# A change to a kernel

A Trainium2 kernel in raw Bass. Each change is traced through the code before it is run; then its result is given, and at the end why.

## The inputs

The reference program's inputs, by name, type and shape:

~~~text
x: float32 [6250, 128]
src: int32 [100000]
dst: int32 [100000]
edge_attr_32: float32 [100000, 32]
edge_weight: float32 [100000]
L0_gnn_W1: float32 [128, 128]
L0_gnn_b1: float32 [128]
L0_gnn_W2: float32 [128, 1]
L0_gnn_b2: float32 [1]
L0_gnn_W4: float32 [128, 128]
L0_gnn_b4: float32 [128]
L1_gnn_W0: float32 [128, 128]
L1_gnn_b0: float32 [128]
L1_gnn_W1: float32 [128, 128]
L1_gnn_b1: float32 [128]
L1_gnn_attention: float32 [2, 4, 32]
L1_gnn_scale: float32 [2, 4, 32]
L1_gnn_offset: float32 [2, 4, 32]
L2_gnn_Wq: float32 [128, 128]
L2_gnn_bq: float32 [128]
L2_gnn_Wk: float32 [128, 128]
L2_gnn_bk: float32 [128]
L2_gnn_Wv: float32 [128, 128]
L2_gnn_bv: float32 [128]
L2_gnn_We: float32 [32, 8]
L2_gnn_be: float32 [8]
L2_gnn_Wo: float32 [128, 128]
L2_gnn_bo: float32 [128]
L2_gnn_ln1_g: float32 [128]
L2_gnn_ln1_b: float32 [128]
L2_gnn_W1: float32 [128, 512]
L2_gnn_b1: float32 [512]
L2_gnn_W2: float32 [512, 128]
L2_gnn_b2: float32 [128]
L2_gnn_ln2_g: float32 [128]
L2_gnn_ln2_b: float32 [128]
L3_gnn_W1: float32 [128, 128]
L3_gnn_a_src1: float32 [4, 32]
L3_gnn_a_dst1: float32 [4, 32]
L3_gnn_b1: float32 [128]
L3_gnn_W2: float32 [128, 128]
L3_gnn_a_src2: float32 [4, 32]
L3_gnn_a_dst2: float32 [4, 32]
L3_gnn_b2: float32 [128]
~~~

## The kernel

This version passes the check below. Parts that the changes do not touch are left out, as marked.

~~~python
import concourse.bass as bass
from concourse import mybir
from contextlib import ExitStack
F32 = mybir.dt.float32
I32 = mybir.dt.int32
BF16 = mybir.dt.bfloat16
ALU = mybir.AluOpType
ACT = mybir.ActivationFunctionType
AX = mybir.AxisListType
N = 6250
E = 100000
D = 128
P = 128
CH = 784
EP = P * CH
B = 14
NG = CH // B
IT = NG // 2
# ... lines 19 to 21 left out
KG = NB // KB
# ... lines 23 to 29 left out
ROW = 132
ITEM = 138
TURN = {0: 0, 2: 1, 3: 2, 4: 3}
HEADS = [1, 4, 8, 4, 4]
HD1 = [129, 33, 17, 33, 33]
FW = [h * d for h, d in zip(HEADS, HD1)]
GW = [256, 136, 264, 136, 136]
VO = [128, 0, 128, 0, 0]
SW = [129, 136, 144, 136, 136]
ZW = [ROW, ROW, ROW, 4, 4]
GMAX, SMAX = max(GW), max(SW)
# ... lines 41 to 44 left out
class Steps:
    def __init__(self, sem, start=0):
        self.sem, self.count = sem, start
    def add(self, by=1):
        self.count += by
    def value(self):
        return self.count
def build(nc, a, out):
    with ExitStack() as ctx:
        def sb(name, shape, dt=F32):
            return ctx.enter_context(nc.sbuf_tensor(name, shape, dt))
        def sem(name):
            return ctx.enter_context(nc.semaphore(name))
# ... lines 58 to 72 left out
        dstf = sb("dstf", [P, 2, B, ROW])
        sums = sb("sums", [P, 2 * B * SMAX])
        msg = sb("msg", [P, B * max(FW)])
# ... lines 76 to 79 left out
        cont = sb("cont", [P, CH])
# ... lines 81 to 111 left out
        df = sb("df", [P, 8 * (B + 1)])
# ... lines 113 to 117 left out
        fixr = sb("fixr", [P, SMAX])
        fixm = sb("fixm", [P, 4, 8])
        fixk = sb("fixk", [P, 16])
        zrow = sb("zrow", [P, ROW])
# ... lines 122 to 130 left out
        zsts = [rows[:, o + k * KB * ROW:o + (k + 1) * KB * ROW] for k in range(ZS)]
# ... lines 132 to 135 left out
        dflat = dstf[:, :, :, :].rearrange("p s b d -> p (s b d)")
        hT = dflat[:, 0:4 * KB * P].rearrange("p (c n) -> p c n", c=4)
        sflat = small[:, :, :].rearrange("p a b -> p (a b)")
# ... lines 139 to 142 left out
        def hot(tile, at, w):
            half = B * w // 2
            return tile[:, at:at + half].bitcast(BF16).rearrange("p (b w) -> p b w", b=B)
        def hot_turned(tile, at, w):
            half = B * w // 2
            return tile[:, at:at + half].bitcast(BF16).rearrange("p (w b) -> p w b", b=B)
# ... lines 149 to 157 left out
        ex = df
# ... lines 159 to 174 left out
        lowT = msg[0:LB, 0:7 * P // 2].bitcast(BF16).rearrange("r (b c) -> r b c", b=7)
        zeros = sums[:, 0:B * ROW]
# ... lines 177 to 203 left out
        lows = [hot(msg, s * ntile // 2, P) for s in range(2)]
# ... lines 205 to 213 left out
        psA = ctx.enter_context(nc.psum_tensor("psA", [P, 4096], F32))
        psMf = psA[:, 0:2048]
        psM = psMf.rearrange("p (a b) -> p a b", b=512)
        psT = psA[:, 2048:3072]
        psX = psA[:, 3072:4096]
        msgp = psA[:, 0:B * max(FW)]
        gated = psA[:, 2 * D:(B + 2) * D]
        exq = psA[:, B * max(FW):B * max(FW) + 8 * (B + 1)]
# ... lines 222 to 227 stand in the diff
        seenf = psA[:, seen_at:seen_at + CH]
        seen = seenf.rearrange("p (w b) -> p w b", b=16)
        earlier = psA[:, seen_at + CH:seen_at + CH + P]
        nodep = psA[:, seen_at + CH + P:seen_at + CH + P + 1]
        lowg = psA[:, seen_at + CH + P + 1:seen_at + CH + P + 1 + 7 * B]
        RANKS = [(0, 10, 3072), (10, B, 3584)]
        cells = psA[:, 3968:3968 + NB]
        dcells = psM[:, 3, 0:NB]
        AR = 11
        msg_at = [j * ROW for j in range(AR)] + [1536 + j * ROW for j in range(B - AR)]
        w2p = psA[:, 2048 + B * D:2048 + B * D + D]
# ... lines 239 to 254 left out
        attr_ready = sem("attr_ready")
        sort_open = sem("sort_open")
        payload_ready = sem("payload_ready")
        held_copied = sem("held_copied")
        ones_ready = sem("ones_ready")
        keys_in = sem("keys_in")
        sorted_landed = [sem(f"sorted_landed{k}") for k in range(3)]
        sorted_used = sem("sorted_used")
# ... lines 263 to 268 stand in the diff
        zeroed = sem("zeroed")
        slim_zeroed = sem("slim_zeroed")
        zero_tile = sem("zero_tile")
        pool_const = sem("pool_const")
        consts = sem("consts")
        ends_ready = sem("ends_ready")
        endsT_ready = sem("endsT_ready")
        ends_copied = sem("ends_copied")
# ... lines 277 to 315 left out
        dve_step = sem("dve_step")
# ... lines 317 to 319 left out
        dst_landed = [sem(f"dst_landed{s}") for s in range(2)]
        dst_used = sem("dst_used")
# ... lines 322 to 326 left out
        scores_ready = sem("scores_ready")
        weights_ready = sem("weights_ready")
        sums_ready = sem("sums_ready")
        sums_saved = [sem(f"sums_saved{s}") for s in range(2)]
# ... lines 331 to 366 left out
        n_stage = sem("n_stage")
# ... lines 368 to 374 left out
        zfirst_in = sem("zfirst_in")
# ... lines 376 to 379 left out
        def grp(it):
            return bass.ds(it * KB, KB)
# ... lines 382 to 398 left out
        def _(sp):
            for q, by in ((rows_used, 2), (sums_saved[0], 16), (sums_saved[1], 16),
                          (dst_used, 2), (attr_turned, 2), (attr_copied, 1), (ebias_done, 1), (ebias_kept, 1),
# ... lines 402 to 441 left out
            wide = spread_wide.rearrange("(p c) d -> p c d", c=CH)
            for g in range(NG):
                sp.dma_start(wide[:, g * B:(g + 1) * B, :].rearrange("p b d -> p (b d)"), zeros).then_inc(zeroed, 16)
# ... lines 445 to 450 left out
            sp.dma_start(states_by_width[129][EP:EP + 1, :], sflat[0:1, 0:129]).then_inc(empty_rows, 16)
            sp.dma_start(states_by_width[144][EP:EP + 1, :], sflat[0:1, 0:144]).then_inc(empty_rows, 16)
            sp.dma_start(states_by_width[136][EP:EP + 1, :], sflat[0:1, 144:280]).then_inc(empty_rows, 16)
# ... lines 454 to 475 left out
            for ph in range(6):
                if ph < 5:
                    for g in range(KG if ph else 0):
                        sp.wait_ge(n_stage, KG * ph + g + 1)
# ... lines 480 to 482 left out
                        sp.dma_start(dst_table[ph].rearrange("(b p) w -> p b w", p=P)[:, grp(g), :],
                                     zslot(ph, g)[:, 0:KB * ZW[ph]].rearrange("p (b w) -> p b w", b=KB)).then_inc(dtab_saved, 16)
                else:
                    for g in range(KG - 1):
                        sp.wait_ge(n_stage, KG * ph + g + 1)
                        sp.dma_start(out[0:(NB - 1) * P, :].rearrange("(b p) w -> p b w", p=P)[:, grp(g), :],
                                     X[:, grp(g), :]).then_inc(outp, 16)
                    sp.wait_ge(n_stage, KG * 6)
# ... lines 491 to 504 left out
                view = spread[ph].rearrange("(p c) d -> p c d", c=CH)
# ... lines 506 to 509 left out
                if ZW[ph] == 4:
                    sp.dma_start(dflat[:, 0:CH * 4], view.rearrange("p c d -> p (c d)")).then_inc(slim_in, 16)
                if ZW[ph] == ROW:
                    for g in range(NG):
                        sp.wait_ge(dst_used, g + 1 + ph * NG)
                        sp.dma_start(dstf[:, g % 2, :, :].rearrange("p b d -> p (b d)"),
                                     view[:, g * B:(g + 1) * B, :].rearrange("p b d -> p (b d)")).then_inc(dst_landed[g % 2], 16)
# ... lines 517 to 521 left out
                if ph == 1:
                    for s in range(2):
                        sp.wait_ge(sort_out[s], 16 * B * IT)
# ... lines 525 to 536 left out
        def _(pool):
# ... lines 538 to 574 left out
            def spread_rows(ph, g):
                pool.wait_ge(n_stage, KG * ph + g + 1)
# ... lines 577 to 581 left out
            for ph in range(6):
# ... lines 583 to 587 left out
                ahead = 4 if ph == 3 else 3
# ... lines 589 to 601 left out
                pool.indirect_dma_start(zrow[:, 0:ZW[ph]], None, dst_table[ph][:, :],
                                        bass.IndirectOffsetOnAxis(ap=fixi[:, 0:1], axis=0)).then_inc(zfirst_in, 16)
# ... lines 604 to 616 left out
                else:
                    pool.wait_ge(tab_saved, 16 * KG * (TURN[ph] + 1))
                    for it in range(IT):
                        for s in range(2):
                            g = it * 2 + s
                            pool.wait_ge(idx_staged, g + (1 + TURN[ph] * (NG + 2)))
                            pool.wait_ge(rows_used, g + (1 + TURN[ph] * NG))
# ... lines 624 to 629 left out
                    for s in range(2):
                        pool.wait_ge(sums_saved[s], 16 + 16 * IT * (TURN[ph] + 1))
# ... lines 632 to 636 left out
                pool.indirect_dma_start(states[ph][:, :], bass.IndirectOffsetOnAxis(ap=fixi[:, k:k + 1], axis=0),
                                        fixr[:, 0:SW[ph]], None).then_inc(fix_out, 16)
                pool.wait_ge(fix_out, 16 * (ph + 1))
        @block.tensor
        def _(pe):
# ... lines 642 to 655 left out
            pe.matmul(dcells, ident[:, :], zrow[:, 0:NB], start=False, stop=True, skip_group_check=True).then_inc(dhist_done, 1)
# ... lines 657 to 716 left out
            for ph in range(5):
                def turn_x(tile, ready, count):
# ... lines 719 to 721 left out
                    pe.wait_ge(n_xT, xt.value())
                def project(k):
                    if k >= 3:
                        pe.wait_ge(n_stage, KG * ph + k - 2)
# ... lines 726 to 731 left out
                def table_rows(k):
# ... lines 733 to 735 left out
                    if k:
                        pe.wait_ge(n_stage, KG * ph + k)
# ... lines 738 to 741 left out
                if ph == 3:
                    pe.wait_ge(bias3f_ready, 1)
                    project(0)
                    for k in range(KG):
                        turn_x(x1s[k % 2], x1_ready, k + 1)
                        for i in range(8):
                            if i >= 2:
                                gel.add()
                                pe.wait_ge(n_gelu, gel.value())
# ... lines 751 to 759 left out
                        pe.wait_ge(n_gelu, gel.value())
# ... lines 761 to 767 left out
                for g in range(KG if ph != 3 else 0):
                    free = KG * ph + g
                    if ph == 1:
                        if g:
                            pe.wait_ge(n_evict, g)
                        else:
                            pe.wait_ge(bias3_ready, 1)
                            pe.wait_ge(n_stage, KG)
                        for b in range(KB):
                            pe.matmul(mm256[:, b, :], onesb[:, :], bias3[:, :], start=b % 2 == 0, stop=False, skip_group_check=True)
                    if ph:
                        x.add()
                        pe.wait_ge(n_x, x.value())
                    turn(KB, lambda b: t1[:, b, 0:D] if ph else X[:, g * KB + b, :]).then_inc(n_t, 1)
                    xt.add()
                    pe.wait_ge(n_xT, xt.value())
                    w = 256 if ph < 3 else 136
                    if free and ph != 1:
                        pe.wait_ge(n_stage, free)
# ... lines 787 to 797 left out
                if ph == 1:
# ... lines 799 to 803 left out
                    for it in range(IT):
                        for s in range(2):
                            g = it * 2 + s
                            pe.wait_ge(attr_landed[s], it * 48 + 48)
# ... lines 808 to 819 left out
                H, F, d1 = HEADS[ph], FW[ph], HD1[ph]
                last = sums[:, (B + B - 1) * SW[ph]:2 * B * SW[ph]]
                pe.wait_ge(sums_ready, NG * (ph + 1))
                if ph == 0:
                    pe.matmul(psX[:, 0:F], chains[0][:, :], last[:, 0:F], start=True, stop=True).then_inc(st_carry, 1)
# ... lines 825 to 840 left out
        def _(act):
# ... lines 842 to 854 left out
            def save_first_tables(g):
                act.wait_ge(n_stage, g + 1)
                act.dma_start(table[0].rearrange("(b p) w -> p b w", p=P)[:, grp(g), :],
                              stage[:, 0:KB * GW[0]].rearrange("p (b w) -> p b w", b=KB)).then_inc(tab_saved, 16)
                act.dma_start(dst_table[0].rearrange("(b p) w -> p b w", p=P)[:, grp(g), :],
                              zslot(0, g)[:, 0:KB * ZW[0]].rearrange("p (b w) -> p b w", b=KB)).then_inc(dtab_saved, 16)
            act.wait_ge(endsT_ready, 1)
            act.activation(endT, psX[0:NB, 128:128 + P], ACT.Copy).then_inc(ends_copied, 1)
            def low_digits():
                act.wait_ge(lowT_done, 1)
                act.activation(lowT[:, 0:4, :].rearrange("r b c -> r (b c)"), psT[0:LB, 0:512], ACT.Copy)
                act.activation(lowT[:, 4:7, :].rearrange("r b c -> r (b c)"), psT[0:LB, 512:7 * P], ACT.Copy).then_inc(lowT_copied, 1)
            def source_ends():
                act.wait_ge(ends1_T, 1)
                act.wait_ge(ends_saved, 16)
                act.activation(endT, psT[0:NB, 0:P], ACT.Copy).then_inc(ends1_copied, 1)
            def payloads():
# ... lines 872 to 874 left out
                for g in range(NG):
                    s, ce = g % 2, slice(g * B, (g + 1) * B)
                    act.wait_ge(dst_used, 2 + NG + g + 1)
# ... lines 878 to 881 left out
                    act.activation(payload[:, s, :, ROW:ROW + 4], heldS[:, :, D:ROW], ACT.Copy).then_inc(held_copied, 1)
                    act.activation(payload[:, s, :, ITEM - 2], ew[:, ce], ACT.Copy)
                    act.activation(payload[:, s, :, ITEM - 1], src[:, ce], ACT.Copy).then_inc(payload_ready, 1)
            def sorted_pass():
                n = 4 * (B + 1)
                def exponentials(g):
                    act.wait_ge(scores_ready, NG + g + 1)
                    act.activation(exqs[g % 2], df[:, 0:n], ACT.Exp).then_inc(weights_ready, 1)
                def scale_tail(g):
                    act.wait_ge(weighed, g + 1)
                    for j in range(AR, B):
                        for h in range(4):
                            w = h * (B + 1) + j + 1
                            m = act.activation(psA[:, msg_at[j] + 33 * h:msg_at[j] + 33 * (h + 1)], srows[g % 3][:, j + 1, 33 * h:33 * (h + 1)],
                                               ACT.Copy, scale=exqs[g % 2][:, w:w + 1])
                    m.then_inc(tail_scaled, 1)
                exponentials(0)
                for g in range(NG):
                    scale_tail(g)
                    act.wait_ge(attr_turned, g + 3)
                    act.activation(attrT[:, 0:3 * P], psT[:, 0:3 * P], ACT.Copy)
                    act.activation(attrT[0:64, 3 * P:4 * P], psT[0:64, 3 * P:4 * P], ACT.Copy).then_inc(attr_copied, 1)
# ... lines 904 to 909 left out
            t = Steps(n_t)
            aq = Steps(n_act)
            ff = Steps(n_ff)
            for ph in range(6):
                def turned(how=ACT.Copy):
                    t.add()
                    act.wait_ge(n_t, t.value())
                    act.activation(xT[:, 0:512], psT[:, 0:512], how)
                    act.activation(xT[:, 512:KB * P], psT[:, 512:KB * P], how).then_inc(n_xT, 1)
                def exponentials(g):
                    act.wait_ge(exp_asked, KG * (ph - 4) + g + 1)
                    act.activation(small[:, 4 - 2 * (g % 2), 0:56], small[:, 3 - 3 * (g % 2), 0:56], ACT.Exp).then_inc(exp_done, 1)
                def call(o_ap, i_ap, f, **kw):
                    aq.add()
                    act.wait_ge(n_act, aq.value())
# ... lines 925 to 944 left out
                def evict(g):
                    act.wait_ge(n_mm, KG + g + 1)
                    z3 = zslot(1, g)[:, 0:KB * ROW].rearrange("p (b w) -> p b w", b=KB)
# ... lines 948 to 953 left out
                    act.activation(msg[:, 0:KB * D].rearrange("p (b d) -> p b d", d=D), mm256[:, :, 0:D], ACT.Relu).then_inc(n_evict, 1)
                def normed(g):
# ... lines 956 to 958 left out
                    m.then_inc(n_stage, 1)
                def features(g):
# ... lines 961 to 967 left out
                    if ph == 4:
# ... lines 969 to 971 left out
                        act.wait_ge(n_stage, KG * ph + g + 1)
                        act.activation(aux[:, grp(g), 0:D], mm256[:, :, 0:D], ACT.Copy).then_inc(own_kept, 1)
# ... lines 974 to 981 left out
                    if ph in (1, 2):
                        act.activation(X[:, grp(g), :], t1[:, :, 0:D], ACT.Copy).then_inc(n_kept, 1)
                def keep(g):
                    turned()
                    act.activation(X[:, grp(g), :], yq, ACT.Copy).then_inc(n_kept, 1)
                if ph == 3:
                    turned()
                    inner(0)
                    for k in range(KG):
                        turned()
                        for i in range(8):
# ... lines 993 to 995 left out
                            act.wait_ge(n_ff, ff.value())
# ... lines 997 to 1023 left out
                if ph == 5:
                    normed(KG - 1)
                    continue
                H, d1, F, W = HEADS[ph], HD1[ph], FW[ph], SW[ph]
                if ph == 1:
                    payloads()
                    sorted_pass()
                else:
                    act.wait_ge(rows_used, 2 + TURN[ph] * NG)
                    for s in range(2):
                        act.activation(idx[:, s, :], src[:, s * B:(s + 1) * B], ACT.Copy).then_inc(idx_staged, 1)
# ... lines 1035 to 1047 stand in the diff
                            act.wait_ge(weights_ready, g + 1)
                            for j in range(B):
                                at = (s * B + j) * GW[0] + D
                                m = act.activation(gated[:, j * D:(j + 1) * D], rows[:, at:at + D], ACT.Copy, scale=wt[:, s, j:j + 1])
                                if j in MSG_PARTS[:-1]:
                                    m.then_inc(msg_ready, 1)
# ... lines 1054 to 1060 stand in the diff
                            m = act.activation(S3[:, :, F:F + H].rearrange("p b h -> p h b"), mx3[:, :, 1:B + 1], ACT.Copy)
                            if g < NG - 1:
                                act.activation(sc3[:, :, 0], mx3[:, :, B], ACT.Copy)
                                m = act.activation(nf3[:, :, 1:B + 1], cont[:, (g + 1) * B:(g + 2) * B].unsqueeze(1).to_broadcast([P, H, B]),
                                                   ACT.Copy, scale=BIG, bias=-BIG)
                            m.then_inc(next_ready, 1)
                        act.wait_ge(rows_used, g + (3 + TURN[ph] * NG))
                        act.activation(idx[:, s, :], src[:, bass.ds((g + 2) * B, B)], ACT.Copy).then_inc(idx_staged, 1)
                        act.wait_ge(sums_ready, g + (1 + ph * NG))
                        if ph >= 3:
# ... lines 1071 to 1077 stand in the diff
                                      sums[:, s * B * W:(s + 1) * B * W]).then_inc(sums_saved[s], 16)
                if ph == 0:
                    source_ends()
                    continue
                act.wait_ge(st_diff, ph)
                act.activation(dflat[:, 1024:1024 + H * P], dflat[:, 1024:1024 + H * P], ACT.Exp).then_inc(st_exp, 1)
                act.wait_ge(st_turn, ph)
                for k in range(H // 4):
                    m = act.activation(dflat[:, 2048 + k * 512:2048 + (k + 1) * 512], psM[:, 2 + k, :], ACT.Copy)
                m.then_inc(st_copy, 1)
                act.wait_ge(fix_pair, ph)
                act.activation(fixm[:, 2:4, 0:H], fixm[:, 0:2, 0:H], ACT.Exp).then_inc(fix_exp, 1)
        @block.vector
        def _(dve):
            st = Steps(dve_step)
            def link(ins):
                ins.then_inc(dve_step, 1)
                st.add()
                dve.wait_ge(dve_step, st.value())
            def note(ins):
                ins.then_inc(dve_step, 1)
                st.add()
            def tell(ins, steps):
                ins.then_inc(steps.sem, 1)
                steps.add()
                dve.wait_ge(steps.sem, steps.value())
            def tt(o_, a_, b_, op):
                return dve.tensor_tensor(o_, a_, b_, op)
# ... lines 1106 to 1115 left out
            link(dve.memset(zrow[:, :], 0.0))
# ... lines 1117 to 1119 left out
            link(dve.memset(sflat[:, 0:280], 0.0))
            link(dve.memset(sflat[:, 136:144], -BIG))
            dve.memset(sflat[:, 276:280], -BIG).then_inc(consts, 1)
# ... lines 1123 to 1127 left out
            link(dve.tensor_copy(numbers, colf[:, :].unsqueeze(2).to_broadcast([P, P, B])))
# ... lines 1129 to 1134 left out
            for g in range(NG):
                s, ce = g % 2, slice(g * B, (g + 1) * B)
                dve.wait_ge(dhist_used, g + 1)
                tt(dhotL[s], dlowb[:, ce].unsqueeze(1).to_broadcast([P, P, B]), numbers, ALU.is_equal)
                tt(dhotH[s], dhighb[:, ce].unsqueeze(1).to_broadcast([P, NB, B]), numbers[:, 0:NB, :], ALU.is_equal).then_inc(dhist_ready, 1)
# ... lines 1140 to 1165 left out
            def first_edges():
# ... lines 1167 to 1171 left out
                link(tt(cont[:, 1:CH], dstF[:, 1:CH], dstF[:, 0:CH - 1], ALU.is_equal))
# ... lines 1173 to 1178 left out
            def fold_weights():
                for p, (ks, kd) in ((3, ("L3_gnn_a_src1", "L3_gnn_a_dst1")), (4, ("L3_gnn_a_src2", "L3_gnn_a_dst2"))):
                    for k, name in enumerate((ks, kd)):
                        link(tt(fixr[:, 0:D], WA[p][:, 0:D], bias[:, bb(name), :], ALU.mult))
                        link(red(WA[p][:, D + 4 * k:D + 4 * k + 4], fixr[:, 0:D].rearrange("p (h d) -> p h d", h=4)))
            def mark_sources(g):
                ce = slice(g * B, (g + 1) * B)
                tt(hotS, lowb[:, ce].unsqueeze(1).to_broadcast([P, P, B]), numbers, ALU.is_equal)
                tt(hotSH, highb[:, ce].unsqueeze(1).to_broadcast([P, NB, B]), numbers[:, 0:NB, :], ALU.is_equal).then_inc(hist_ready, 1)
# ... lines 1188 to 1228 left out
            def hold_row(holds, g, j):
                if j:
                    dve.wait_ge(hold_step, holds.value())
                elif g:
                    dve.wait_ge(held_copied, g)
                    dve.wait_ge(dst_landed[g % 2], 16 + 16 * IT + 16 * (g // 2))
# ... lines 1235 to 1241 left out
                else:
                    m.then_inc(dst_used, 1)
            def build(g):
# ... lines 1245 to 1251 left out
                dve.wait_ge(dve_step, st.value())
                link(tt(same[s], lows[s], lowg[:, g % 7 * B:(g % 7 + 1) * B].unsqueeze(2).to_broadcast([P, B, P]), ALU.is_equal))
                tt(same[s], same[s], earlier.unsqueeze(1).to_broadcast([P, B, P]), ALU.mult).then_inc(built, 1)
                dve.wait_ge(built, g + 3)
            def place_edges(holds, g):
# ... lines 1257 to 1273 left out
                dve.wait_ge(dve_step, st.value())
# ... lines 1275 to 1277 left out
                dve.wait_ge(dve_step, st.value())
# ... lines 1279 to 1285 left out
            def sort_edges():
                holds = Steps(hold_step, (B - 1) * NG)
                dve.memset(payload[:, :, :, 0:ROW].rearrange("p s b (h d) -> p (s b) h d", d=33)[:, :, :, 32:33], 1.0).then_inc(ones_ready, 1)
# ... lines 1289 to 1296 left out
                dve.wait_ge(zfirst_in, 32)
                dve.wait_ge(dst_landed[0], 16 + 16 * IT)
                for j in range(B):
                    hold_row(holds, 0, j)
                dve.wait_ge(dst_used, 2 + NG + 1)
                for g in range(NG):
                    place_edges(holds, g)
                    dve.wait_ge(dst_used, 2 + NG + min(g + 2, NG))
# ... lines 1305 to 1308 left out
            for g in range(M0):
# ... lines 1310 to 1313 left out
                tt(dhotH[s], highb[:, ce].unsqueeze(1).to_broadcast([P, NB, B]), numbers[:, 0:NB, :], ALU.is_equal).then_inc(hist_ready, 1)
# ... lines 1315 to 1334 left out
            def h4(ap, h):
                return ap.rearrange("p b (h d) -> p b h d", h=h)
            def sm(k, h):
                return small[:, k, 0:KB * h].rearrange("p (b h) -> p b h", h=h)
            def ask(ins):
# ... lines 1340 to 1342 left out
                dve.wait_ge(n_actd, ad.value())
# ... lines 1344 to 1357 left out
            def take_spread():
                ad.add()
                dve.wait_ge(n_actd, ad.value())
# ... lines 1361 to 1376 left out
            def sorted_pass():
                H, d1, F, W = 4, 33, ROW, 136
# ... lines 1379 to 1382 left out
                def hb(ap):
                    return ap[:, 0:n].rearrange("p (h b) -> p h b", h=H)
# ... lines 1385 to 1387 left out
                def fronted():
                    dve.wait_ge(front_step, fs.value())
# ... lines 1390 to 1410 left out
                def below_max(g):
                    fronted()
                    tt(df[:, 0:n], sc[:, 0:n], mx[:, 0:n], ALU.subtract).then_inc(scores_ready, 1)
                def keep_max(g):
                    S3 = ssums[g % 3].rearrange("p (b w) -> p b w", w=W)
# ... lines 1416 to 1418 left out
                def weigh(g):
                    e3x = hb(exqs[g % 2])[:, :, 1:B + 1]
                    dve.wait_ge(weights_ready, NG + g + 1)
                    tt(e3x, e3x, srows[g % 3][:, 1:B + 1, ITEM - 2].unsqueeze(1).to_broadcast([P, H, B]), ALU.mult).then_inc(weighed, 1)
                def messages(g):
                    eq = hb(exqs[g % 2])
                    Sp = ssums[(g - 1) % 3][:, (B - 1) * W:B * W]
# ... lines 1426 to 1428 left out
                    tt(msgp[:, 0:AR * F].rearrange("p (b h d) -> p b h d", b=AR, h=H), h4(srows[g % 3][:, 1:AR + 1, 0:F], H),
                       eq[:, :, 1:AR + 1].rearrange("p h b -> p b h").unsqueeze(3).to_broadcast([P, AR, H, d1]), ALU.mult).then_inc(sorted_used, 1)
# ... lines 1431 to 1434 left out
                def add_row(g, j):
                    S3 = ssums[g % 3].rearrange("p (b w) -> p b w", w=W)
                    if j:
                        dve.wait_ge(acc_step, accs.value())
# ... lines 1439 to 1447 left out
                def edge_bias(g):
                    dve.wait_ge(ebias_done, g + 2)
                    tt(e3[:, :, g * B:(g + 1) * B], psX[:, 0:8 * B].rearrange("p (b h) -> p h b", h=8),
                       beb[:, :].unsqueeze(2).to_broadcast([P, 8, B]), ALU.add).then_inc(ebias_kept, 1)
# ... lines 1452 to 1509 left out
            for ph in range(6):
# ... lines 1511 to 1519 left out
                if ph > 0:
                    H, d1, F = HEADS[ph - 1], HD1[ph - 1], FW[ph - 1]
# ... lines 1522 to 1529 left out
                def inner(g):
                    x1 = x1s[g % 2]
                    mm.add()
                    dve.wait_ge(n_mm, mm.value())
                    tell(tt(x1, mmO, X[:, grp(g), :], ALU.add), pr)
                    spread_of(x1)
                def outer_first(g):
                    dve.wait_ge(x1_ready, g + 1)
                    dve.wait_ge(n_kept, kp.value())
                    link(tt(yq, x1s[g % 2], bcol("L2_gnn_ln1_g"), ALU.mult))
                    ff2.add()
                    dve.wait_ge(n_ff2, ff2.value())
# ... lines 1542 to 1558 left out
                def features(g, first=False):
                    Xg = X[:, grp(g), :]
                    Ag = aux[:, grp(g), 0:D]
                    if not first and ph < 5:
                        dve.wait_ge(n_t, tn.value())
                    if ph in (1, 2) and not first or ph in (2, 4) and first:
                        dve.wait_ge(n_kept, kp.value())
# ... lines 1566 to 1570 left out
                    if ph == 1:
                        link(tt(f1, Xg, R[:, :, D:D + 1].to_broadcast([P, KB, D]), ALU.mult))
                        tell(tt(f1, f1, R[:, :, 0:D], ALU.subtract), usd)
                        link(tt(f1, f1, Ag, ALU.add))
                        centre(f1)
                    if ph == 2:
                        Rh = h4(R[:, :, 0:F], 4)
                        link(ts(sm(2, 4), Rh[:, :, :, 32], 1e-10, ALU.max))
                        link(dve.reciprocal(sm(2, 4), sm(2, 4)))
                        tell(tt(h4(f1, 4), Rh[:, :, :, 0:32], sm(2, 4).unsqueeze(3).to_broadcast([P, KB, 4, 32]), ALU.mult), usd)
# ... lines 1581 to 1585 left out
                    if ph in (4, 5):
                        Rh = h4(R[:, :, 0:F], 4)
# ... lines 1588 to 1596 left out
                        link(tt(pair, pair, small[:, 6, 0:28].unsqueeze(1).to_broadcast([P, 2, 28]), ALU.mult))
                        if ph == 5 and g >= 2:
                            dve.wait_ge(n_stage, KG * 5 + g - 1)
                        tell(tt(h4(mix, 4), Rh[:, :, :, 0:32], e1.unsqueeze(3).to_broadcast([P, KB, 4, 32]), ALU.mult), usd)
                        if ph == 5 and g:
                            take_spread()
                        link(tt(h4(f2, 4), h4(Ag, 4), e2.unsqueeze(3).to_broadcast([P, KB, 4, 32]), ALU.mult))
                        link(tt(mix, mix, f2, ALU.add))
                        if ph == 4:
                            tell(tt(mix, mix, bcol("L3_gnn_b1"), ALU.add), x)
# ... lines 1607 to 1613 left out
                def tables(g):
                    Ag = aux[:, grp(g), 0:D]
                    mm.add()
                    dve.wait_ge(n_evict, g + 1) if ph == 1 else dve.wait_ge(n_mm, mm.value())
                    if g and ph != 1:
                        dve.wait_ge(tab_saved, 16 * (KG * TURN[ph] + g))
                    z3 = zslot(ph, g)[:, 0:KB * ZW[ph]].rearrange("p (b w) -> p b w", b=KB)
# ... lines 1621 to 1628 left out
                    if ph == 0:
# ... lines 1630 to 1633 left out
                        tell(tt(z3[:, :, 0:D], m1, bcol("L0_gnn_b1"), ALU.add), stg)
                        link(tt(Ag, Ag, indeg[:, grp(g)].unsqueeze(2).to_broadcast([P, KB, D]), ALU.mult))
                        link(tt(Ag, Ag, X[:, grp(g), :], ALU.add))
                    if ph == 1:
                        link(tt(f2, z3[:, :, 0:D], bcol("att"), ALU.mult))
                        link(red(sm(2, 4), h4(f2, 4)))
                        tell(stt(z3[:, :, D:ROW], sm(2, 4), 0.2, sm(2, 4), ALU.mult, ALU.max), stg)
                        norm(f3, f2, 4, f3)
                        link(tt(f3, f3, bcol("scale1"), ALU.mult))
                        tell(tt(Ag, f3, bcol("offset1"), ALU.add), opn)
                    if ph == 2:
                        link(tt(st4[:, :, 0:D], m1, bcol("L2_gnn_bq"), ALU.add))
                        link(tt(h4(st4[:, :, D:GW[2]], 8)[:, :, :, 0:16], h4(mmX, 8), h4(bcol("L2_gnn_bv"), 8), ALU.add))
                        spread_free()
                        tell(tt(z3[:, :, 0:D], m2, bcol("L2_gnn_bk"), ALU.add), stg)
                    if ph in (3, 4):
                        link(cp(h4(st4[:, :, 0:132], 4)[:, :, :, 0:32], h4(m1, 4)))
# ... lines 1651 to 1656 left out
                        tell(stt(aux[:, grp(g), D:D + 4], sm(2, 4), 0.2, sm(2, 4), ALU.mult, ALU.max), stg)
# ... lines 1658 to 1689 left out
                if ph == 5:
                    take_spread()
                    continue
                if ph == 0:
                    first_edges()
                    dve.memset(cont[:, 0:1], 0.0).then_inc(chains_ready, 1)
# ... lines 1696 to 1709 left out
                H, d1, F, W, V = HEADS[ph], HD1[ph], FW[ph], SW[ph], VO[ph]
                n = H * (B + 1)
                def hb(ap):
                    return ap[:, 0:n].rearrange("p (h b) -> p h b", h=H)
                if ZW[ph] == 4:
                    dve.wait_ge(slim_in, 16 * (ph - 2))
                    dve.wait_ge(zfirst_in, 16 * (ph + 1))
                    z = dflat[:, 0:CH * 4].rearrange("p (c h) -> p c h", h=4)
                    link(cp(z[:, 0, :], zrow[:, 0:4]))
                    for h in range(4):
                        link(dve.tensor_tensor_scan(ebuf[:, h * CH:(h + 1) * CH], cont[:, :], z[:, :, h], 0.0, ALU.mult, ALU.add))
                e3 = ebuf[:, :].rearrange("p (h c) -> p h c", c=CH)
                if ph != 1:
                    for s in range(2):
                        dve.wait_ge(sums_saved[s], 16 + 16 * IT * TURN[ph])
                    link(dve.memset(sums[:, (2 * B - 1) * W:2 * B * W], 0.0))
# ... lines 1726 to 1732 stand in the diff
                su = Steps(sums_ready, NG * ph)
                ru = Steps(rows_used, 2 + NG * TURN.get(ph, 0))
                sr = Steps(scores_ready, NG * ph)
# ... lines 1736 to 1741 stand in the diff
                    return cont[:, g * B:(g + 1) * B]
                def hold(g, j, first=False):
                    s = g % 2
                    prev = held[:, j - 1, :] if j else held[:, B - 1, :]
                    if j:
                        dve.wait_ge(hold_step, holds.value())
                    if first and j == 0:
                        m = cp(held[:, 0, :], zrow[:, 0:D])
                    else:
                        m = stt(held[:, j, :], prev, same_chain(g)[:, j:j + 1], dstf[:, s, j, 0:D], ALU.mult, ALU.add)
                    if j < B - 1:
                        m.then_inc(hold_step, 1)
                        holds.add()
                    else:
                        m.then_inc(dst_used, 1)
                        du.add()
                def turned_messages(g, G3, Sp):
                    eq = hb(chain_exq)
# ... lines 1760 to 1772 stand in the diff
                        ahead = not (last and s)
                        G3 = rows[:, s * B * GW[ph]:(s + 1) * B * GW[ph]].rearrange("p (b w) -> p b w", b=B)
                        S3 = sums[:, s * B * W:(s + 1) * B * W].rearrange("p (b w) -> p b w", b=B)
                        Sp = sums[:, ((2 - s) * B - 1) * W:(2 - s) * B * W]
                        ce = bass.ds(g * B, B)
                        dve.wait_ge(rows_landed[s], it * (16 * B) + (16 * B + TURN[ph] * IT * 16 * B))
                        if ph == 0:
                            G1 = G3[:, :, 0:D]
                            link(tt(G1, held, G1, ALU.subtract))
                            link(stt(G1, G1, 0.0, w2p.unsqueeze(1).to_broadcast([P, B, D]), ALU.max, ALU.mult))
                            if g >= M0:
                                mark_sources(g)
                            tell(red(ex[:, s * B:(s + 1) * B], G1), sr)
                            dve.wait_ge(gate_ready, g + 1)
                            link(ts(wt[:, s, :], ex[:, s * B:(s + 1) * B], 1.0, ALU.add))
                            tell(dve.reciprocal(wt[:, s, :], wt[:, s, :]), wr)
                            dve.wait_ge(sums_saved[s], it * 16 + 16)
                            note(dve.tensor_tensor_scan(S3[:, :, D], same_chain(g), wt[:, s, :], Sp[:, D:D + 1], ALU.mult, ALU.add))
# ... lines 1791 to 1797 stand in the diff
                                link(tt(s3, G3[:, :, 132:136].rearrange("p b h -> p h b"), e3[:, 0:4, ce], ALU.add))
                                link(stt(s3, s3, 0.2, s3, ALU.mult, ALU.max))
                            if g:
                                dve.wait_ge(next_ready, g + (TURN[ph] - 1) * NG)
                            link(dve.tensor_tensor_scan(fm[:, 0:n], nf[:, 0:n], sc[:, 0:n], 0.0, ALU.add, ALU.max))
                            link(dve.tensor_tensor_scan(mx[:, 0:n][:, ::-1], nf[:, 1:n + 1][:, ::-1], fm[:, 0:n][:, ::-1], 0.0, ALU.add, ALU.max))
                            tell(tt(df[:, 0:n], sc[:, 0:n], mx[:, 0:n], ALU.subtract), sr)
# ... lines 1805 to 1818 stand in the diff
                        for j in range(B):
                            if ph == 0 and j in [0] + [k + 1 for k in MSG_PARTS[:-1]]:
                                if j <= MSG_PARTS[-2]:
                                    parts.add()
                                    dve.wait_ge(msg_ready, parts.value())
                                else:
                                    dve.wait_ge(rows_used, g + 3)
                            if j:
                                dve.wait_ge(acc_step, accs.value())
                                prev = S3[:, j - 1, 0:A]
                            else:
                                prev = fixr[:, 0:A] if ph else Sp[:, 0:A]
                            m = stt(S3[:, j, 0:A], prev, same_chain(g)[:, j:j + 1], part[:, j * A:(j + 1) * A], ALU.mult, ALU.add)
# ... lines 1832 to 1834 left out
                            else:
                                m.then_inc(sums_ready, 1)
                                su.add()
                            if wide and ahead:
                                if ph == 0 and j == 0:
                                    dve.wait_ge(hist_used, g + 1)
                                hold(g + 1, j)
                        dve.wait_ge(sums_ready, su.value())
                        if wide and ahead:
                            dve.wait_ge(dst_used, du.value())
                wr = Steps(weights_ready)
                if ph != 1:
# ... lines 1847 to 1853 stand in the diff
                            hold(0, j, first=True)
                        dve.wait_ge(dst_used, du.value())
                    for it in range(IT):
                        turn(it, it == IT - 1)
                if ph == 0:
                    dve.wait_ge(first_end, 16)
                    link(tt(chunkf[:, 1:2], firstk[:, 0:1], chunkf[:, 0:1], ALU.min))
                    dve.tensor_scalar(fixi[:, 1:2], chunkf[:, 1:2], -1.0, None, ALU.add).then_inc(fix1_ready, 1)
                    dve.wait_ge(fix1_ready, 1)
                last = sums[:, (2 * B - 1) * W:2 * B * W]
                if ph == 0:
                    dve.wait_ge(st_carry, 1)
                    dve.wait_ge(fix_in, 16)
                    dve.tensor_tensor(fixr[:, 0:F], fixr[:, 0:F], psX[:, 0:F], ALU.add).then_inc(fix_ready, 1)
# ... lines 1868 to 1875 stand in the diff
                dg = dflat[:, 0:H * P].rearrange("p (h c) -> p h c", h=H)
                vv = dflat[:, 1024:1024 + H * P].rearrange("p (h c) -> p h c", h=H)
                dve.tensor_tensor(dg, ident[:, :].unsqueeze(1).to_broadcast(three), last[:, F:F + H].unsqueeze(2).to_broadcast(three),
                                  ALU.mult).then_inc(st_diag, 1)
                dve.wait_ge(st_max, ph)
                link(tt(vv, psMf[:, 0:H * P].rearrange("p (h c) -> p h c", h=H), fars[int(ph == 1)][:, :].unsqueeze(1).to_broadcast(three), ALU.add))
                link(red(fixk[:, 0:H], vv, ALU.max))
                dve.tensor_tensor(vv, vv, fixk[:, 0:H].unsqueeze(2).to_broadcast(three), ALU.subtract).then_inc(st_diff, 1)
                dve.wait_ge(fix_in, 16 * (ph + 1))
                link(tt(fixk[:, 8:8 + H], fixk[:, 0:H], fixr[:, F:F + H], ALU.max))
                link(tt(fixm[:, 0, 0:H], fixr[:, F:F + H], fixk[:, 8:8 + H], ALU.subtract))
# ... lines 1887 to 1891 left out
                link(tt(hd(msg[:, 0:F]), hd(psX[:, 0:F]), fixm[:, 3, 0:H].unsqueeze(2).to_broadcast([P, H, d1]), ALU.mult))
                link(tt(hd(fixr[:, 0:F]), hd(fixr[:, 0:F]), fixm[:, 2, 0:H].unsqueeze(2).to_broadcast([P, H, d1]), ALU.mult))
                link(tt(fixr[:, 0:F], fixr[:, 0:F], msg[:, 0:F], ALU.add))
                dve.tensor_copy(fixr[:, F:F + H], fixk[:, 8:8 + H]).then_inc(fix_ready, 1)
# ... lines 1896 to 1927 left out
~~~

## The check

Each version is built for the chip and then run in the instruction-level simulator with its race detector on. The run must end, and the outputs must be finite and agree with the reference within bounds. A version can fail by a data race, a semaphore race, a deadlock, NaN or inf, wrong values, a read of memory that it has not written, or a refusal by the build. The simulator fills memory that was never written with NaN and refuses most reads of bytes that still belong to an earlier tile.

## Change 1, to the kernel above

~~~diff
--- before.py
+++ after.py
@@ -222,6 +222,11 @@
         chain_msg = psA[:, 0:(B + 1) * 132]
         chain_gate = rows[:, 5120:5120 + (B + 1) * 132]
         chain_exq = psA[:, 2048:2048 + 4 * (B + 1)]
+        wide_msg = psA[:, 0:(B + 1) * 136]
+        wide_held = psA[:, 2048:2048 + (B + 1) * D]
+        wide_exq = psA[:, 2048 + (B + 1) * D:2048 + (B + 1) * D + 8 * (B + 1)]
+        acc_gate = msg[:, 0:(B + 1) * 34].bitcast(BF16)
+        hold_gate = msg[:, (B + 1) * 34:(B + 1) * 66].bitcast(BF16)
         held = psA[:, 2048:2048 + B * D].rearrange("p (b d) -> p b d", d=D)
         heldS = psA[:, 0:B * ROW].rearrange("p (b d) -> p b d", d=ROW)
         seen_at = 2048
@@ -263,6 +268,10 @@
         pass_saved = [sem(f"pass_saved{k}") for k in range(3)]
         front_step = sem("front_step")
         gates_ready = sem("gates_ready")
+        turned2 = sem("turned2")
+        mixed2 = sem("mixed2")
+        wide_gates = sem("wide_gates")
+        carried2 = sem("carried2")
         states_turned = sem("states_turned")
         weighed = sem("weighed")
         tail_scaled = sem("tail_scaled")
@@ -1035,13 +1044,35 @@
                 def chain_gates(g):
                     act.activation(chain_gate.rearrange("p (f b) -> p f b", b=B + 1)[:, :, 1:B + 1],
                                    cont[:, g * B:(g + 1) * B].unsqueeze(1).to_broadcast([P, F, B]), ACT.Copy).then_inc(gates_ready, 1)
+                def wide_gates_of(gate, feats, g):
+                    return act.activation(gate.rearrange("p (f b) -> p f b", b=B + 1)[:, :, 1:B + 1],
+                                          cont[:, g * B:(g + 1) * B].unsqueeze(1).to_broadcast([P, feats, B]), ACT.Copy)
+                def turn_held(g):
+                    view = wide_held.rearrange("p (f b) -> p f b", b=B + 1)
+                    act.wait_ge(dst_landed[g % 2], 16 + 32 * IT + 16 * (g // 2))
+                    if g:
+                        act.wait_ge(mixed2, g)
+                        act.activation(view[:, :, 0], view[:, :, B], ACT.Copy).then_inc(carried2, 1)
+                        act.wait_ge(carried2, g)
+                        act.activation(view[:, :, 1:B + 1].rearrange("p f b -> p b f"), dstf[:, g % 2, :, 0:D], ACT.Copy)
+                    else:
+                        act.wait_ge(zfirst_in, 48)
+                        act.activation(view[:, :, 0:2], zrow[:, 0:D].unsqueeze(2).to_broadcast([P, D, 2]), ACT.Copy)
+                        act.activation(view[:, :, 2:B + 1].rearrange("p f b -> p b f"), dstf[:, 0, 1:B, 0:D], ACT.Copy)
+                    wide_gates_of(hold_gate, 64, g).then_inc(turned2, 1)
                 if ph >= 3:
                     act.wait_ge(n_stage, KG * (ph + 1))
                     act.wait_ge(n_kept, 3 * KG)
                     chain_gates(0)
+                if ph == 2:
+                    act.wait_ge(n_stage, KG * 3)
+                    turn_held(0)
+                    wide_gates_of(acc_gate, 68, 0).then_inc(wide_gates, 1)
                 for it in range(IT if ph != 1 else 0):
                     for s in range(2):
                         g = it * 2 + s
+                        if ph == 2 and g < NG - 1:
+                            turn_held(g + 1)
                         act.wait_ge(scores_ready, g + (1 + ph * NG))
                         if ph == 0:
                             act.activation(ex[:, s * B:(s + 1) * B], ex[:, s * B:(s + 1) * B], ACT.Exp, scale=-1.0, bias=b2b[:, 0:1]).then_inc(gate_ready, 1)
@@ -1054,7 +1085,7 @@
                             m.then_inc(rows_used, 1)
                         else:
                             n = H * (B + 1)
-                            act.activation((chain_exq if ph >= 3 else exq)[:, 0:n], df[:, 0:n], ACT.Exp).then_inc(weights_ready, 1)
+                            act.activation((chain_exq if ph >= 3 else wide_exq)[:, 0:n], df[:, 0:n], ACT.Exp).then_inc(weights_ready, 1)
                             act.wait_ge(sums_saved[s], it * 16 + (16 + 16 * IT * TURN[ph]))
                             mx3, sc3, nf3 = (t[:, 0:n].rearrange("p (h b) -> p h b", h=H) for t in (mx, sc, nf))
                             S3 = sums[:, s * B * W:(s + 1) * B * W].rearrange("p (b w) -> p b w", b=B)
@@ -1071,7 +1102,12 @@
                             act.activation(S3[:, :, 0:F], chain_msg.rearrange("p (f b) -> p b f", b=B + 1)[:, 1:B + 1, :], ACT.Copy).then_inc(states_turned, 1)
                             if g < NG - 1:
                                 chain_gates(g + 1)
-                            act.wait_ge(states_turned, g + 1 + (ph - 3) * NG)
+                            act.wait_ge(states_turned, g + 1 + (ph - 2) * NG)
+                        if ph == 2:
+                            act.activation(S3[:, :, 0:F], wide_msg.rearrange("p (f b) -> p b f", b=B + 1)[:, 1:B + 1, :], ACT.Copy).then_inc(states_turned, 1)
+                            if g < NG - 1:
+                                wide_gates_of(acc_gate, 68, g + 1).then_inc(wide_gates, 1)
+                            act.wait_ge(states_turned, g + 1)
                         if ph:
                             act.wait_ge(next_ready, g + 1 + TURN[ph] * NG - NG)
                         act.dma_start(states[ph][0:EP, :].rearrange("(p c) w -> p c w", c=CH)[:, bass.ds(g * B, B), :].rearrange("p b w -> p (b w)"),
@@ -1726,7 +1762,10 @@
                     if ph >= 3:
                         dve.wait_ge(n_kept, kp.value())
                         link(dve.memset(chain_gate.rearrange("p (f b) -> p f b", b=B + 1)[:, :, 0], 0.0))
-                    link(dve.memset(held[:, B - 1, :], 0.0)) if ZW[ph] == ROW else None
+                    if ph == 2:
+                        for gate in (acc_gate, hold_gate):
+                            link(dve.memset(gate.rearrange("p (f b) -> p f b", b=B + 1)[:, :, 0], 0.0))
+                    link(dve.memset(held[:, B - 1, :], 0.0)) if ph == 0 else None
                     link(cp(w2p, bias[:, bb("L0_gnn_W2"), :])) if ph == 0 else None
                     link(dve.memset(mx[:, :], 0.0))
                 du = Steps(dst_used, 2 + NG * ph)
@@ -1736,6 +1775,7 @@
                 holds = Steps(hold_step, (B - 1) * NG * ph)
                 accs = Steps(acc_step, (B - 1) * NG * ph)
                 parts = Steps(msg_ready)
+                mxd = Steps(mixed2)
                 wide = int(ZW[ph] == ROW)
                 part, A = (msgp, F) if ph else (gated, D)
                 def same_chain(g):
@@ -1760,13 +1800,33 @@
                     by_feature = chain_msg.rearrange("p (h d b) -> p h d b", h=H, b=B + 1)
                     dve.wait_ge(weights_ready, g + (1 + NG * ph))
                     if g:
-                        dve.wait_ge(states_turned, g + (ph - 3) * NG)
+                        dve.wait_ge(states_turned, g + (ph - 2) * NG)
                     note(tt(by_feature[:, :, :, 0], Sp[:, 0:F].rearrange("p (h d) -> p h d", h=H), eq[:, :, 0].unsqueeze(2).to_broadcast([P, H, d1]), ALU.mult))
                     dve.wait_ge(gates_ready, g + 1 + (ph - 3) * NG)
                     tell(tt(by_feature[:, :, :, 1:B + 1].rearrange("p h d b -> p b h d"), h4(G3[:, :, 0:F], H),
                             eq[:, :, 1:B + 1].rearrange("p h b -> p b h").unsqueeze(3).to_broadcast([P, B, H, d1]), ALU.mult), ru)
                     dve.wait_ge(dve_step, st.value())
                     tell(dve.tensor_tensor_scan(chain_msg, chain_gate, chain_msg, 0.0, ALU.mult, ALU.add), su)
+                def hold_turn(g):
+                    dve.wait_ge(turned2, g + 1)
+                    dve.tensor_tensor_scan(wide_held[:, 0:64 * (B + 1)], hold_gate, wide_held[:, 0:64 * (B + 1)], 0.0, ALU.mult, ALU.add)
+                    dve.tensor_tensor_scan(wide_held[:, 64 * (B + 1):D * (B + 1)], hold_gate, wide_held[:, 64 * (B + 1):D * (B + 1)],
+                                           0.0, ALU.mult, ALU.add).then_inc(dst_used, 1)
+                    du.add()
+                def wide_messages(g, G3, Sp):
+                    eq = hb(wide_exq)
+                    by_feature = wide_msg.rearrange("p (h d b) -> p h d b", h=H, b=B + 1)
+                    dve.wait_ge(weights_ready, g + (1 + NG * ph))
+                    if g:
+                        dve.wait_ge(states_turned, g)
+                    note(tt(by_feature[:, :, :, 0], Sp[:, 0:F].rearrange("p (h d) -> p h d", h=H), eq[:, :, 0].unsqueeze(2).to_broadcast([P, H, d1]), ALU.mult))
+                    tell(tt(by_feature[:, :, :, 1:B + 1].rearrange("p h d b -> p b h d"), h4(G3[:, :, V:V + F], H),
+                            eq[:, :, 1:B + 1].rearrange("p h b -> p b h").unsqueeze(3).to_broadcast([P, B, H, d1]), ALU.mult), ru)
+                    dve.wait_ge(dve_step, st.value())
+                    dve.wait_ge(wide_gates, g + 1)
+                    half = 68 * (B + 1)
+                    dve.tensor_tensor_scan(wide_msg[:, 0:half], acc_gate, wide_msg[:, 0:half], 0.0, ALU.mult, ALU.add)
+                    tell(dve.tensor_tensor_scan(wide_msg[:, half:2 * half], acc_gate, wide_msg[:, half:2 * half], 0.0, ALU.mult, ALU.add), su)
                 def turn(it, last):
                     for s in range(2):
                         g = it * 2 + s
@@ -1791,7 +1851,9 @@
                         else:
                             s3 = hb(sc)[:, :, 1:B + 1]
                             if ph == 2:
-                                link(tt(G3[:, :, 0:D], G3[:, :, 0:D], held, ALU.mult))
+                                dve.wait_ge(dst_used, du.value())
+                                tell(tt(G3[:, :, 0:D], G3[:, :, 0:D],
+                                        wide_held.rearrange("p (f b) -> p b f", b=B + 1)[:, 1:B + 1, :], ALU.mult), mxd)
                                 link(red(s3.rearrange("p h b -> p b h"), h4(G3[:, :, 0:D], 8)))
                                 link(stt(s3, s3, 0.25, e3[:, :, ce], ALU.mult, ALU.add))
                             if ph >= 3:
@@ -1805,14 +1867,10 @@
                             if ph >= 3:
                                 turned_messages(g, G3, Sp)
                                 continue
-                            dve.wait_ge(sums_saved[s], it * 16 + (16 + 16 * IT * TURN[ph]))
-                            dve.wait_ge(weights_ready, g + (1 + NG * ph))
-                            e3x = hb(exq)[:, :, 1:B + 1]
-                            note(tt(fixr[:, 0:F].rearrange("p (h d) -> p h d", h=H), Sp[:, 0:F].rearrange("p (h d) -> p h d", h=H),
-                                    hb(exq)[:, :, 0].unsqueeze(2).to_broadcast([P, H, d1]), ALU.mult))
-                            tell(tt(msgp[:, 0:B * F].rearrange("p (b h d) -> p b h d", b=B, h=H), h4(G3[:, :, V:V + F], H),
-                                    e3x.rearrange("p h b -> p b h").unsqueeze(3).to_broadcast([P, B, H, d1]), ALU.mult), ru)
-                            dve.wait_ge(dve_step, st.value())
+                            if ahead:
+                                hold_turn(g + 1)
+                            wide_messages(g, G3, Sp)
+                            continue
                         if wide and ahead:
                             nxt = (it + s) * 16 + (16 + 16 * IT * ph)
                             dve.wait_ge(dst_landed[1 - s], nxt)
@@ -1847,7 +1905,9 @@
                     if ph:
                         link(cp(hb(sc)[:, :, 0], hb(mx)[:, :, B]))
                         link(ts(hb(nf)[:, :, 1:B + 1], same_chain(0).unsqueeze(1).to_broadcast([P, H, B]), -1.0, ALU.add, BIG, ALU.mult))
-                    if wide:
+                    if ph == 2:
+                        hold_turn(0)
+                    if ph == 0:
                         dve.wait_ge(dst_landed[0], 16 + 16 * IT * ph)
                         dve.wait_ge(zfirst_in, 16 * (ph + 1))
                         for j in range(B):
@@ -1868,8 +1928,7 @@
                     dve.wait_ge(fix_ready, 1)
                     source_bases()
                     continue
-                if ph >= 3:
-                    dve.wait_ge(states_turned, (ph - 2) * NG)
+                dve.wait_ge(states_turned, (ph - 1) * NG) if ph > 1 else None
                 if ph > 1:
                     dve.wait_ge(next_ready, TURN[ph] * NG)
                 three = [P, H, P]
~~~

### Trace

1. The hunks, in order.
 - Views: `wide_msg` psA 0:2040, `wide_held` psA 2048:3968, `wide_exq` psA 3968:4088, `acc_gate` on msg 0:510, `hold_gate` on msg 510:990, both as BF16.
 - Semaphores added: `turned2`, `mixed2`, `wide_gates`, `carried2`.
 - Scalar stream: `wide_gates_of` and `turn_held`, a start block for ph 2, and `turn_held(g + 1)` at each iteration's head.
 - Exp for ph 2 now writes `wide_exq`.
 - `states_turned` offset goes from ph - 3 to ph - 2. ph 2 copies `wide_msg` into S3.
 - Vector stream: memsets of gate column 0; the held memset only in ph 0; `mxd`; `hold_turn`, `wide_messages`.
 - The ph 2 product now reads `wide_held`. The old ph 2 message block is removed, with its `sums_saved` wait.
 - The ph 2 prologue calls `hold_turn(0)`. The final wait on `states_turned` covers ph 2.

2. Sizes. B = 14, so B+1 = 15. `wide_msg` is 15·136 = 2040 columns, banks 0 to 3. `wide_held` is 15·128 = 1920 columns, ending at 3968, banks 4 to 7. `wide_exq` is 8·15 = 120 columns, ending at 4088 of 4096, in bank 7. `acc_gate` has 510 fp32 = 1020 BF16 = 68·15. `hold_gate` has 480 fp32 = 960 BF16 = 64·15. msg is 14·136 = 1904 wide, so both fit.

3. Start of ph 2. The Scalar engine waits `n_stage` ≥ 3·KG, which the last `tables` call of ph 2 reaches with `tell(tt(z3[:, :, 0:D], m2, ...), stg)`, its last printed use of PSUM there. `turn_held(0)` waits `dst_landed[0]` ≥ 16 + 32·IT and `zfirst_in` ≥ 48, the values the old code used at ph 2. Columns 0 and 1 get zrow, and 2 to 14 get dstf rows 1 to 13. With gate column 0 zero and cont[:,0] zero by `dve.memset(cont[:, 0:1], 0.0)`, the scan gives zrow at edge 0, as the old `cp(held[:, 0, :], zrow[:, 0:D])` did.

4. Are all gate bytes written before a scan? Column 0 comes from the linked Vector memset, columns 1 to 14 from `wide_gates_of`, whose increment the scan waits for: `turned2` ≥ g+1 or `wide_gates` ≥ g+1. At g = 0, 1 and NG-1 = 55 the counts are 1, 2 and 56. Covered.

5. Slot counts. `dst_used` begins ph 2 at 2 + 2·NG. `hold_turn(0)` makes 3 + 2·NG, which releases the load of group 2 into slot 0. The Scalar read of slot 0 precedes `turned2`, and the scan follows that. With 56 calls the total is 2 + 3·NG, the start value of ph 3. `carried2` is raised once per g ≥ 1 and waited at g. `mixed2` ≥ g is raised by the product of group g-1. No cycle shows: `turn_held(g+1)` needs only product g, which comes before `scores_ready` g.

6. `states_turned` counts 56 in ph 2, so ph 3 waits g + 1 + 56 on the Scalar side and g + 56 on the Vector side, and the final wait is (ph - 1)·NG = 112 for ph 3. Consistent. The removed `sums_saved` wait: in ph 2 S3 features are now written by the Scalar engine after its own `sums_saved[s]` wait. Closed.

7. The product in ph 2. The lines are `tell(tt(G3[:, :, 0:D], G3[:, :, 0:D],` and `wide_held.rearrange("p (f b) -> p f b", b=B + 1)[:, 1:B + 1, :], ALU.mult), mxd)`. Does the sliced view match G3? G3 is `rearrange("p (b w) -> p b w", b=B)`, so `G3[:, :, 0:D]` is [128, 14, 128]. `wide_held` has 1920 columns; with b = 15 the named order is p, f, b, so the view is [128, 128, 15]. The slice `1:B + 1` falls on the second dimension, which is f, and keeps features 1 to 14. The third dimension stays whole at 15. The result is [128, 14, 15], or 210 elements per partition against 1792.

8. Could that pattern be intended or made to match? The writers show the layout: `turn_held` fills through `view[:, :, 1:B + 1].rearrange("p f b -> p b f")`, giving [128, 14, 128]. The copy out of `wide_msg` uses `rearrange("p (f b) -> p b f", b=B + 1)[:, 1:B + 1, :]`, edges second. Only the product's operand keeps f before b while slicing as if b came first. No `to_broadcast` is applied, and 15 is not 1, so no broadcast reading joins 15 to 128. `tt` is a plain `return dve.tensor_tensor(o_, a_, b_, op)` and does not reshape. The elementwise instruction thus gets output and first input of 14·128 and a second input of 14·15. This is met while the instruction stream is being built, on the first `turn(0, ...)` of ph 2, before any simulation.

9. Remaining: bank 7. After `tell(tt(df...), sr)` the Vector engine goes at once to `hold_turn(g + 1)`, which waits only `turned2` ≥ g+2. Its second scan covers columns 3008 to 3967, banks 5 to 7. The Scalar engine, released by `scores_ready`, writes Exp to `wide_exq` at 3968 in bank 7. `weights_ready` is waited only after the scans, so nothing orders the two. The Trainium skill's page on PSUM says any two engines on one bank and quadrant at once collide, even on disjoint columns. The first scan of 960 elements probably outlasts the short Exp, so the overlap is possible rather than certain.

10. `wide_messages`: column 0 is Sp times exq column 0, columns 1 to 14 the messages, [128, 14, 8, 17] on each side. Each scan half is 68·15 = 1020 columns and starts at a feature boundary, where the gate is zero. Only one of the two scan inputs is in PSUM. Legal as printed.

11. Weighing. The bank 7 overlap of step 9 needs a simulated run and a particular timing. The operand mismatch of steps 7 and 8 is present on every schedule and is reached while the kernel is built: 14×128 against 14×15. The forecast is a refusal by the build over operand shapes. Should the builder let such an operand through, wrong values or the bank conflict would be next.

Verdict before the run: the build refuses it (chance of passing: 3 in 100).

### Result

The version failed with a data race.

~~~text
PsumBankConflict: PSUM bank conflict (core 0): DVE READ(psA) and the earlier Activation WRITE(psA) both use PSUM bank 7, partitions 0-31, and nothing orders them: the earlier instruction is Activation instruction #2307 and engine DVE is only synchronized with Activation instructions through #2306.
Prior Instruction I-25115 : ACT Activation wait:S[scores_ready]>=113 out=[dt.float32@psA_set+3968:[[4096, 128], [1, 120]]] in=[dt.float32@df_set:[[120, 128], [1, 120]], 0, 1, 0] func=ActivationFunctionType.Exp  update:S[weights_ready]++1
Current Instruction I-40024 : DVE TensorScalarPtr out=[dt.float32@psA_set+3008:[[4096, 128], [1, 960]]] in=[dt.bfloat16@msg_set+1020:[[3808, 128], [1, 960]], 0, dt.float32@psA_set+3008:[[4096, 128], [1, 960]]] op0=AluOpType.mult reverse0=False op1=AluOpType.add reverse1=False apply_transpose=False is_tensor_scalar_addr=False is_scalar_tensor_tensor=True is_tensor_tensor_scan=True negate_second_output=False  update:S[dst_used]++1
~~~

## Trying a fix

Step 9 found it: the `wide_exq` Exp writes psA from 3968, and the second scan of `hold_turn` spans 3008 to 3967, so both use bank 7. The count 113 is group 0 of ph 2. The scan must come after `weights_ready` for the same group.

~~~diff
--- before.py
+++ after.py
@@ -1869,4 +1869,5 @@
                                 continue
                             if ahead:
+                                dve.wait_ge(weights_ready, g + (1 + NG * ph))
                                 hold_turn(g + 1)
                             wide_messages(g, G3, Sp)
~~~

The Exp of group g completes before either scan of group g + 1, and the next Exp waits for `scores_ready`, which follows the scans. No cycle appears, because that Exp needs only the scores and `turn_held(g + 1)`, which needs product g. The main risk is an ordering or a value that the first message hid, at the phase boundary or in left-out lines; the printed counts agree. Chance of passing: 82 in 100.

The patched version passed the check.

The run confirms that the program passes once the wait on `weights_ready` stands ahead of `hold_turn(g + 1)`; the patched version was not run on a chip. The patch cures the fault. It gives up overlap of the Exp with the first scan, in banks 4 and 5. "needs only the scores and `turn_held(g + 1)`, which needs product g" is incomplete: that call also waits for `dst_landed`, released by an earlier `hold_turn`. "Must come after" is too strong: an Exp output outside banks 4 to 7, which the two scans use, for example in SBUF, would also remove this conflict.

## Why change 1 failed

The Trainium skill's page on PSUM gives the deciding rule: two engines on one bank and quadrant need an order between them, even on disjoint columns. Before the change `exq` began at column 1904, in bank 3. `held` began at 2048, in bank 4, and the old message block waited for `weights_ready` before its next accumulation and hold steps. By that page a chip raises a collision error, and may read wrong data or drop writes, if the accesses overlap in time.

The trace in hindsight. Steps 7, 8 and 11 forecast a refusal by the build over an operand of [128, 14, 15]. The build made a program that ran into phase 2, and the patched version passes with the product line unchanged, so its values are right. That fits an operand of 14 edges by 128 features and not the one that step 7 derived, so the mismatch of steps 7 and 8 and the forecast of step 11 are wrong.

Step 5 says that `turn_held(g+1)` needs only product g. It also waits for `dst_landed`, though no cycle follows from that.

Step 9 had the real pair, columns and missing wait right. It weighed the fault by how long the first scan and the Exp last, and step 11 made it depend on "a particular timing". The detector judges ordering, so the missing wait is enough for a report on any timing. It deserved the first rank.

To carry over. When a new view is placed in psA, work out every bank that it and its neighbours touch, and check that accesses of two engines to one bank and one 32-partition quadrant are ordered by a semaphore, whatever their durations. Do not let a forecast of a shape refusal by the build push such a finding down to a matter of timing.
